# A change to a kernel

A Trainium2 kernel in raw Bass. Each change is traced through the code before it is run; then its result is given, and at the end why.

## The inputs

The reference program's inputs, by name, type and shape:

~~~text
x: float32 [64, 64, 256]
cond_1024: float32 [64, 256]
mask_Bx1x1xS_ff0: float32 [64, 1, 1, 64]
L0_cond_c_attn_w: float32 [256, 768]
L0_cond_c_attn_b: float32 [768]
L0_cond_c_proj_w: float32 [256, 256]
L0_cond_c_proj_b: float32 [256]
L0_cond_uk_w: float32 [256, 256]
L0_cond_uk_b: float32 [256]
L0_cond_uv_w: float32 [256, 256]
L0_cond_uv_b: float32 [256]
L0_attn_Wq: float32 [256, 256]
L0_attn_bq: float32 [256]
L0_attn_Wk: float32 [256, 256]
L0_attn_bk: float32 [256]
L0_attn_Wv: float32 [256, 256]
L0_attn_bv: float32 [256]
L0_attn_gamma: float32 [256]
L0_attn_beta: float32 [256]
L0_cond2_Wx: float32 [256, 1024]
L0_cond2_Wh: float32 [256, 1024]
L0_cond2_b: float32 [1024]
L0_ffn_w_gate: float32 [704, 256]
L0_ffn_w_up: float32 [704, 256]
L0_ffn_w_down: float32 [256, 704]
~~~

## The kernel

This version passes the check below. Parts that the changes do not touch are left out, as marked.

~~~python
from contextlib import ExitStack
import concourse.bass as bass
from concourse import mybir
from concourse.alu_op_type import AluOpType as ALU
F32 = mybir.dt.float32
F16 = mybir.dt.float16
BF16 = mybir.dt.bfloat16
ACT = mybir.ActivationFunctionType
AX = mybir.AxisListType
B = 64
S = 64
D = 256
H = 16
HD = D // H
FF = 704
BLK = 16
P = 128
C = D // P
NT = B * S // P
KEYS = S + 1
# ... lines 21 to 27 left out
BIAS_C = sum(n for _, n, _ in BIASES)
W_A = 32.0
W_P = 32.0
W_L = 16.0
# ... lines 32 to 45 left out
class Tile:
    def __init__(self, loop, b):
        self.loop, self.b, self.parity = loop, b, b % 2
    def number(self):
        return self.b if self.loop is None else self.loop * 2 + self.b
    def pair(self):
        return self.b // 2 if self.loop is None else self.loop + self.b // 2
    def count(self, nth=1, per=1, back=0):
        c = per * (self.b - back) + nth
        return c if self.loop is None else self.loop * (2 * per) + c
    def pair_count(self, back=0):
        c = 16 * (self.b // 2 - back + 1)
        return c if self.loop is None else self.loop * 16 + c
def after(eng, sem, value):
    if isinstance(value, int) and value <= 0:
        return
    eng.wait_ge(sem, value)
def pipeline(eng, depth, step, first=4):
    last = NT - 2
    def at(n):
        step([Tile(None, n - k) if 0 <= n - k < NT else None for k in range(depth)])
    for n in range(first):
        at(n)
    with eng.Fori(0, (last - first) // 2) as loop:
        for odd in range(2):
            step([Tile(loop, first + odd - k) for k in range(depth)])
    for n in range(last, NT + depth - 1):
# ... lines 73 to 77 left out
class Fp4:
    STEPS = 6
    SCALED = 4
    def __init__(self, sb, name, n, room=None, small=None):
        self.n = n
        self.amax, self.inverse = small or (sb(f"{name}_amax", [P, n // BLK]), sb(f"{name}_inverse", [P, n // BLK]))
        self.scale = sb(f"{name}_scale", [P, n // BLK])
        self.value, self.magnet = room or (sb(f"{name}_value", [P, n]), sb(f"{name}_magnet", [P, n], BF16))
    def magnitude(self, act, n):
        return act.activation(self.magnet[:, 0:n], self.value[:, 0:n], ACT.Abs, scale=MAGIC)
    def round(self, dve, src, n, work, count, magnet_ready, ready_count, steps=range(1, STEPS + 1)):
# ... lines 89 to 91 left out
        run = {
            1: lambda: dve.tensor_reduce(self.amax[:, 0:nb], src, AX.X, ALU.max, apply_absolute_value=True),
            2: lambda: dve.tensor_scalar(self.scale[:, 0:nb], self.amax[:, 0:nb], 1.0 / 6.0, 1e-12, ALU.mult, ALU.max),
            3: lambda: dve.reciprocal(self.inverse[:, 0:nb], self.scale[:, 0:nb]),
            4: lambda: dve.scalar_tensor_tensor(out=blocks(self.value, n), in0=src, scalar=NUDGE,
                                                in1=spread(self.inverse, n), op0=ALU.mult, op1=ALU.mult),
            5: lambda: dve.scalar_tensor_tensor(out=v, in0=mag, scalar=1.25 * MAGIC, in1=v, op0=ALU.max, op1=ALU.subtract),
            6: lambda: dve.scalar_tensor_tensor(out=v, in0=mag, scalar=1.25 * MAGIC, in1=v, op0=ALU.max, op1=ALU.subtract),
        }
        for k in steps:
            if k > 1:
                dve.wait_ge(work, count(k - 1))
            if k == self.SCALED + 1:
                dve.wait_ge(magnet_ready, ready_count)
            run[k]().then_inc(work, 1)
def build(nc, inp, out):
    with ExitStack() as ctx:
        program(nc, ctx, inp, out)
def program(nc, ctx, inp, out):
    (x, cond, mask, attn_w, attn_b, proj_w, proj_b, uk_w, uk_b, uv_w, uv_b, wq, bq, wk, bk, wv, bv,
     gamma, beta, lstm_wx, lstm_wh, lstm_b, w_gate, w_up, w_down, x_columns) = inp
    def sb(name, shape, dt=F32):
        return ctx.enter_context(nc.sbuf_tensor(name, shape, dt))
    def sem(name):
        return ctx.enter_context(nc.semaphore(name))
    pair01 = ctx.enter_context(nc.psum_tensor("bank01", [P, 2 * 512], F32))
    bank2 = ctx.enter_context(nc.psum_tensor("bank2", [P, 512], F32))
    bank = [pair01[:, 0:512], pair01[:, 512:1024], bank2[:, :]]
    wide = ctx.enter_context(nc.psum_tensor("bank345", [P, 3 * 512], F32))
    bank += [wide[:, 512 * i:512 * i + 512] for i in range(3)]
    pair67 = ctx.enter_context(nc.psum_tensor("bank67", [P, 2 * 512], F32))
    bank += [pair67[:, 0:512], pair67[:, 512:1024]]
    o_ps = [bank[4 + e][:, 0:2 * (HD + 1) * (H // 2)].rearrange("p (h m n) -> p h m n", m=2, n=HD + 1) for e in range(2)]
    o_wide = wide[:, 512:1536].rearrange("p (e n) -> p e n", e=2)
    o_part = lambda m, n: o_wide[:, :, 0:2 * (HD + 1) * (H // 2)].rearrange("p e (h m n) -> p e h m n", m=2, n=HD + 1)[:, :, :, m, 0:n]
# ... lines 127 to 133 stand in the diff
    x1_steps = x1_dram.rearrange("(b s) d -> s b d", s=S)
    out_steps = out.rearrange("b s d -> s b d")
    bias_dram = nc.dram_tensor("bias_rows", (3, 3 * D + 3 * D + G4), BF16, kind="Internal").ap()
    vimg_dram = nc.dram_tensor("image_values", (B, H * (HD + 1)), F32, kind="Internal").ap()
    vimg_sides = vimg_dram.rearrange("(n e) c -> e n c", e=2)
    ident = sb("ident", [P, P])
    ident16 = sb("ident16", [P, P], F16)
    head_mask = sb("head_mask", [P, P])
    head_col = sb("head_col", [P, P // HD])
    causal = sb("causal", [P, KEYS])
    ones_bf = sb("ones_bf", [96, P], BF16)
    neg_half = sb("neg_half", [P, 1])
    eps_ln = sb("eps_ln", [P, 1])
    x1T_all = sb("x1T16", [P, 2, C, B, S], F16)
    x1T16 = [x1T_all[:, i] for i in range(2)]
    x1T_room = [t.rearrange("p c b s -> p (c b s)").bitcast(F32) for t in x1T16]
    bias_cols = sb("bias_cols", [P, BIAS_C])
    bias_part = sb("bias_part", [P, 3, BIAS_C], BF16)
    bias_rows = sb("bias_rows_sb", [96, 6 * D], BF16)
    bias_bf = {"attn": bias_rows[:, 0:3 * D], "proj": bias_rows[:, 3 * D:4 * D], "kv2": bias_rows[:, 4 * D:6 * D],
               "lstm": sb("lstm_b_bf", [96, 2, 4, P], BF16)}
    attn16 = sb("attn16", [P, 2, C, 3 * D], F16)
    proj16 = sb("proj16", [P, 2, C, D], F16)
    lin16 = sb("lin16", [P, 2, C, 3 * D], F16)
    wx16 = sb("wx16", [P, 2, C, G4], F16)
    wh16 = sb("wh16", [P, 2, C, G4], F16)
    gu16 = sb("gu16", [P, 2, C, 2 * FF], F16)
    dn16 = sb("dn16", [P, 2, FFC, D], F16)
    img_wT = sb("img_wT", [P, C, 2 * D])
# ... lines 163 to 172 left out
    x_in = sb("x_in", [P, C, 2 * P])
# ... lines 174 to 177 left out
    vimg_in = sb("vimg_in", [P, 2, H, HD + 1])
    o_img = sb("o_img", [P, 2, H, HD + 1])
    add_mask = sb("add_mask", [P, NT, KEYS])
    prob = sb("prob", [P, H, KEYS])
    row_max = sb("row_max", [P, H])
    p16 = sb("p16", [P, H, 2, S], F16)
# ... lines 184 to 187 left out
    onT16 = sb("onT16", [P, 2, D], F16)
# ... lines 189 to 191 left out
    k2 = sb("k2", [P, D])
    v2 = sb("v2", [P, C, P + 2])
# ... lines 194 to 206 left out
    x_res = sb("x_res", [P, 2, D])
# ... lines 208 to 216 left out
    lstm_bias_rows = x_in.rearrange("p c r -> p (c r)")
# ... lines 218 to 225 left out
    xqT16 = sb("xqT16", [P, C, 2, P], F16)
    h_coarse = sb("h_coarse", [P, FF // BLK], BF16)
    h_fine = sb("h_fine", [P, FF // BLK])
    one_h = sb("one_h", [P, FF // BLK])
    hqT16 = sb("hqT16", [P, 2, 2, FFC, P], F16)
    ffn_room = sb("ffn_room", [P, 3 * FFC * D])
    at = 0
    ffn = []
    for n in (FF, FF, FF, FF, FFC * P, 2 * D, 2 * D):
        ffn.append(ffn_room[:, at:at + n])
        at += n
    gate_sig, silu, up_rows, hid, hq = ffn[0:5]
    hq_split = hq.bitcast(F16).rearrange("p (a n) -> p a n", a=2)
    x1_res, out_rows = [a.rearrange("p (q d) -> p q d", q=2) for a in ffn[5:7]]
    fp4_w = {k: Fp4(sb, f"w_{k}", FFC * D, (ffn_room[:, FFC * D * i:FFC * D * (i + 1)],
                                            hqT16[:, 0].rearrange("p a k n -> p (a k n)").bitcast(BF16)))
             for i, k in enumerate(FP4_JOBS)}
    names = """ident_zero v16_zero consts_pool consts_dve w_ps w_hi w_done bias_work bias_stored split_hi scaled_w ffn_ps ffn_hi ffn_done
        cond_ps img_ps img_work kimg_ps vimg_ready vimg_stored setup_done quant_w
        xT_hi xT_lo qk_ps qkv_ps qk_hi qk_again qk_split v_hi v_lo kimg_in
        mask_ready scores_ps masked max_ready shifted probs p_hi p_lo img_part pv_ps sp_passed pe_passed dve_passed
        o_copied o_seeded o_sums o_added o_norm onT_ps onT_hi onT_lo y_ps y_sb yT_ps yT_hi yT_lo q2_ps q2_sb kv2_ps k2_sb v2_sb
        kv_ps kv_masked ctx_ps den_ready den_inv ctx_div resid stats_ready mean_ready var_ready
        rstd_ready neg_ready offset_ready z_ready zg_ready xb_ready x1_ready x1_hi x1_lo x1T_in
        bias_in gates_ps sig_if sig_o tanh_g i_g cell_ready tanh_c h_ready h_hi h_lo
        hT_ps magnet_w magnet_x magnet_h up_sb quant_x xq_ready xq_hi xq_lo b_passed b_zero gate_ps up_ps gate_sig_ready gate_done hid_ready
        quant_h h_parts hq_hi hq_lo down_ps out_ready""".split()
    s = {name: sem(name) for name in names}
# ... lines 254 to 260 stand in the diff
    qkT_in = sem("qkT_in")
    pT_in = [sem(f"pT_in{e}") for e in range(2)]
    x1_loaded = [sem(f"x1_loaded{i}") for i in range(2)]
    out_stored = [sem(f"out_stored{i}") for i in range(2)]
    w_loaded = {k: sem(f"w_loaded_{k}") for k in ("img_b",) +
                ("attn", "proj", "wx", "wh", "wq", "wk", "wv", "uk", "uv", "gate", "up", "down", "small", "cond", "bias_cols", "lstm_rows",
                 "bias")}
    block = ctx.enter_context(nc.Block())
    rows = lambda w: w.rearrange("(c p) n -> p c n", p=P)
    JOBS = ["attn", "uk", "uv", "proj", "wq", "wk", "wv"]
    prob_room = prob[:, :, :].rearrange("p h k -> p (h k)")
    raw_of = {"attn": x1T_room[0][:, 0:6 * D], "proj": x1T_room[0][:, 6 * D:8 * D],
              "wq": x1T_room[0][:, 8 * D:10 * D], "wk": x1T_room[0][:, 10 * D:12 * D],
              "wv": x1T_room[0][:, 12 * D:14 * D], "wx": x1T_room[1][:, 0:2 * G4], "wh": x1T_room[1][:, 2 * G4:4 * G4],
              "uk": prob_room[:, 0:2 * D], "uv": prob_room[:, 2 * D:4 * D]}
    for k in FP4_JOBS:
        raw_of[k] = fp4_w[k].value
    def raw(k, c, n):
        return raw_of[k][:, 0:c * n].rearrange("p (c n) -> p c n", c=c)
    def units(k):
        if k in ("attn", "proj"):
            t, f, n = {"attn": (attn16, W_A, 3 * D), "proj": (proj16, W_P, D)}[k]
            return [([], raw(k, C, n), t[:, 0], t[:, 1], f)]
        found = []
        if k in ("wq", "wk", "wv", "uk", "uv"):
            src = raw(k, C, D)
            ps = lambda bk: bk.rearrange("p (c n) -> p c n", c=C)
            tr = lambda bk: [(ps(bk)[:, c, P * o:P * o + P], src[:, o, P * c:P * c + P]) for c in range(C) for o in range(C)]
            if k in ("uk", "uv"):
                at = D * ("uk", "uv").index(k)
                found.append((tr, ps, img_wT[:, :, at:at + D], None, 1.0))
            else:
                at = D * ("wq", "wk", "wv").index(k)
                found.append((tr, ps, lin16[:, 0, :, at:at + D], lin16[:, 1, :, at:at + D], W_L))
# ... lines 295 to 328 left out
    def unit_source(eng, k, u, i_ps):
        if i_ps is None:
# ... lines 331 to 334 left out
    def ffn_units(t4, place):
        return FFN_AT.get((t4.b, place), []) if t4 and t4.loop is None else []
    FFN_AT = {(NT - 2, "outer"): range(0, 2), (NT - 2, "heads"): range(2, 4), (NT - 1, "outer"): range(4, 6),
              (NT - 1, "ctx"): range(6, 8), (NT - 1, "mean"): range(8, 10), (NT - 1, "end"): range(10, 12)}
    SCALE_AT = {1: "down", 3: "gate", 5: "up"}
    parts3 = ((0, 0), (0, 1), (1, 0))
    def mask_count(t):
        c = 32 * (t.b // 2 + 1)
        return c if t.loop is None else t.loop * 32 + c
    def hold(eng, sem, value, passed):
        if isinstance(value, int) and value <= 0:
            return
        eng.wait_ge(sem, value)
        eng.sem_inc(s[passed], 1)
    def halves(t, e):
        return t[:, 8 * e:8 * e + 8].rearrange("p (r s) n -> p s r n", s=2)
    def out_count(t):
        c = 32 * (t.b // 2)
        return c if t.loop is None else t.loop * 32 + c
    def x_of(t):
        return x_in[:, :, P * t.parity:P * t.parity + P]
    def x_part(t, part):
        return xT16[:, t.parity, part, :].rearrange("p (c r) -> p c r", c=C)
# ... lines 358 to 360 left out
    def _(sp):
# ... lines 362 to 370 left out
        for (name, n, _), b in zip(BIASES, (attn_b, proj_b, bk, bv, lstm_b)):
# ... lines 372 to 375 left out
        sp.dma_start(img_b[:, 0:D], uk_b.partition_broadcast(B)).then_inc(w_loaded["img_b"], 16)
        sp.dma_start(img_b[:, D:2 * D], uv_b.partition_broadcast(B)).then_inc(w_loaded["img_b"], 16)
        sp.wait_ge(s["bias_work"], 8)
        at = 0
        for name, n, row in BIASES:
            sp.dma_start(bias_dram[:, row:row + P * n].rearrange("i (p c) -> p i c", c=n),
                         bias_part[:, :, at:at + n], allow_slow_non_contiguous=True).then_inc(s["bias_stored"], 16)
            at += n
        sp.dma_start(x_in[:, :, :], x_cols_pairs[0]).then_inc(x_loaded, 16)
        sp.dma_start(gamma_sb[:, :], gamma.partition_broadcast(P)).then_inc(small, 16)
        sp.dma_start(beta_sb[:, :], beta.partition_broadcast(P)).then_inc(small, 16)
        sp.dma_start(bq_sb[:, :], bq.rearrange("(c p) -> p c", p=P),
                     allow_slow_non_contiguous=True).then_inc(small, 16)
        sp.wait_ge(s["bias_stored"], 16 * len(BIASES))
        for i in range(3):
            sp.dma_start(bias_rows[32 * i:32 * i + 1, :], bias_dram[i:i + 1, 0:6 * D]).then_inc(w_loaded["bias"], 16)
            sp.dma_start(bias_bf["lstm"][32 * i:32 * i + 1, :, :, :],
                         bias_dram[i:i + 1, 6 * D:].rearrange("o (j h u) -> o h j u", j=4, h=2)).then_inc(w_loaded["bias"], 16)
        for b in range(2):
            sp.dma_start(add_mask[64 * b:64 * b + 64, :, 0:S], mask_sides[b].partition_broadcast(S)).then_inc(mask_loaded, 16)
        def late_loads():
            sp.dma_start(raw("down", C, FF), rows(w_down)).then_inc(w_loaded["down"], 16)
            sp.dma_start(raw("wx", C, G4), rows(lstm_wx)).then_inc(w_loaded["wx"], 16)
            sp.dma_start(raw("wh", C, G4), rows(lstm_wh)).then_inc(w_loaded["wh"], 16)
            sp.wait_ge(s["consts_dve"], 1)
            for k, w in (("gate", w_gate), ("up", w_up)):
                sp.dma_start(raw(k, FFC, D)[:, 0:FFC - 1, :],
                             w[0:P * (FFC - 1), :].rearrange("(c p) n -> p c n", p=P)).then_inc(w_loaded[k], 16)
                sp.dma_start(raw(k, FFC, D)[0:FFR, FFC - 1, :], w[P * (FFC - 1):FF, :]).then_inc(w_loaded[k], 16)
        def probs_turn(t, e):
            hold(sp, s["p_lo"], t.count(e + 1, 2), "sp_passed")
# ... lines 407 to 427 stand in the diff
                hold(sp, s["scores_ps"], t1.count(2, 2, back=1), "sp_passed")
                for b in range(2):
                    r = slice(64 * b, 64 * b + 64)
                    sp.dma_start_transpose(qkT[:, b, :, 0:S], qk16[r].rearrange("p h s d -> p (h s d)")).then_inc(qkT_in, 16)
                if t1.loop is None and t1.b == 0:
# ... lines 433 to 448 stand in the diff
            sp.dma_start(lstm_bias_rows[B * h:B * h + B, :].rearrange("p (j u) -> p j u", j=4),
                         lstm_b.rearrange("(j h u) -> h j u", j=4, h=2)[h].partition_broadcast(B)).then_inc(w_loaded["lstm_rows"], 16)
        for q in range(2):
            sp.wait_ge(x1_stored[q], 16 * NT // 2)
        def step(tiles):
            _, t2, _, t4, t5 = tiles
            if t4:
                q = t4.parity
                after(sp, s["out_ready"], t4.count(back=2))
                if t4.loop is None and t4.b == 0:
                    sp.wait_ge(s["ffn_done"], len(ffn_plan))
                    sp.wait_ge(s["b_zero"], 1)
                for e in range(2):
                    sp.dma_start(x1_res[64 * e:64 * e + 64, q, :], x1_steps[t4.number() * 2 + e]).then_inc(x1_loaded[q], 16)
            if t2:
                hold(sp, s["xq_lo"], t2.count(), "b_passed")
                hold(sp, s["up_ps"], t2.count(back=1), "b_passed")
                for c in range(C):
                    sp.dma_start_transpose(xqT16[:, c, :, :].rearrange("p a (e b) -> p (a e) b", e=2),
                                           xq_split[64 * c:64 * c + 64, :, :].rearrange("p a n -> p (a n)")).then_inc(xqT_in, 16)
            if t4:
                for a, ready in enumerate(("hq_hi", "hq_lo")):
                    hold(sp, s[ready], t4.count(), "b_passed")
                    hold(sp, s["down_ps"], t4.count(back=2), "b_passed")
                    sp.dma_start_transpose(hqT16[:, q, a], hq_split[:, a]).then_inc(hqT_in[a], 16)
            if t5:
                q = t5.parity
                sp.wait_ge(s["out_ready"], t5.count())
                for e in range(2):
                    sp.dma_start(out_steps[t5.number() * 2 + e], out_rows[64 * e:64 * e + 64, q, :]).then_inc(out_stored[q], 16)
        pipeline(sp, 5, step, first=6)
        for q in range(2):
            sp.wait_ge(out_stored[q], 16 * NT)
    @block.gpsimd
    def _(pool):
# ... lines 484 to 499 left out
        c = causal[0:S, 0:S]
        pool.affine_select(out=c, in_=c, compare_op=ALU.is_ge, fill=MASK_OUT * SCORE, base=0,
                           pattern=[[-1, S]], channel_multiplier=1).then_inc(s["ident_zero"], 1)
# ... lines 503 to 511 left out
            pool.tensor_tensor(prob[:, r, :], prob[:, r, :], row_max[:, r, None].to_broadcast([P, 8, KEYS]),
                               ALU.subtract).then_inc(s["shifted"], 1)
        def probs_lo(t, e):
            r = slice(8 * e, 8 * e + 8)
            pool.wait_ge(s["p_hi"], t.count(e + 1, 2))
            pool.tensor_tensor(p16[:, r, 1, :], prob[:, r, 0:S], p16[:, r, 0, :], ALU.subtract).then_inc(s["p_lo"], 1)
        def image_part(t, e):
            pool.wait_ge(s["probs"], t.count(e + 1, 2))
            if e == 0:
                pool.wait_ge(vimg_loaded, t.count(per=32, nth=32))
                after(pool, s["o_seeded"], t.count(back=2))
            weight = prob[:, 8 * e:8 * e + 8, S:KEYS].rearrange("p (s r) k -> p s r k", s=2)
            pool.tensor_tensor(halves(o_img[:, t.parity], e), halves(vimg_in[:, t.parity], e), weight.to_broadcast([P, 2, 4, HD + 1]),
                               ALU.mult).then_inc(s["img_part"], 1)
        def step(tiles):
            t1, t2, _, t4, t5 = tiles
            if t2:
                shift(t2, 0)
            if t1:
                after(pool, s["scores_ps"], t1.count(2, 2, back=1))
                pool.tensor_copy(qkT[:, :, H // 2:H, S:KEYS].rearrange("p b g o -> p g (b o)"),
                                 kimgT[:, :, bass.ds(t1.number() * 2, 2)]).then_inc(s["kimg_in"], 1)
            if t5:
                pool.wait_ge(s["mean_ready"], t5.count())
                after(pool, s["rstd_ready"], t5.count(back=1))
                after(pool, s["z_ready"], t5.count(back=1))
                pool.tensor_tensor(var_eps[:, :], mean_var[:, 1:2], eps_ln[:, :], ALU.add).then_inc(s["var_ready"], 1)
                pool.wait_ge(s["var_ready"], t5.count())
                pool.tensor_tensor(rstd[:, :], var_eps[:, :], neg_half[:, :], ALU.pow).then_inc(s["rstd_ready"], 1)
# ... lines 541 to 553 stand in the diff
                after(pool, x1_stored[t5.parity], t5.pair_count(back=1))
# ... lines 555 to 561 stand in the diff
                    k = SCALE_AT[t4.b]
                    f, n = FP4_JOBS.index(k), N_FP4[k]
                    pool.wait_ge(s["quant_w"], Fp4.STEPS * (f + 1))
                    pool.tensor_tensor(blocks(fp4_w[k].value, n), blocks(fp4_w[k].value, n), spread(fp4_w[k].scale, n),
                                       ALU.mult).then_inc(s["scaled_w"], 1)
                pool.wait_ge(s["ctx_div"], t4.count())
                pool.wait_ge(s["y_sb"], t4.count())
                after(pool, s["z_ready"], t4.count(back=1))
                pool.tensor_tensor(res_rows[:, :], ctx_rows[:, :], y_rows[:, t4.parity, :], ALU.add).then_inc(s["resid"], 1)
        pipeline(pool, 5, step, first=10)
        def step(tiles):
            t1, t2, _, t4 = tiles
            if t2:
                pool.wait_ge(s["quant_x"], t2.count(Fp4.STEPS, Fp4.STEPS))
                after(pool, s["xq_lo"], t2.count(back=1))
                pool.tensor_tensor(blocks(xq, D), blocks(fp4_x.value, D), spread(fp4_x.scale, D),
                                   ALU.mult).then_inc(s["xq_ready"], 1)
            if t4:
                pool.wait_ge(s["quant_h"], t4.count(2, Fp4.STEPS))
                after(pool, s["hq_hi"], t4.count(back=1))
                after(pool, s["hq_lo"], t4.count(back=1))
                pool.tensor_tensor(h_coarse[:, :], fp4_h.scale[:, :], one_h[:, :], ALU.mult).then_inc(s["h_parts"], 1)
                pool.wait_ge(s["h_parts"], t4.count(1, 2))
                pool.tensor_tensor(h_fine[:, :], fp4_h.scale[:, :], h_coarse[:, :], ALU.subtract).then_inc(s["h_parts"], 1)
                pool.wait_ge(s["quant_h"], t4.count(Fp4.STEPS, Fp4.STEPS))
                if t2:
                    pool.wait_ge(s["xq_lo"], t2.count())
                after(pool, hqT_in[0], t4.count(per=16, nth=16, back=1))
                pool.tensor_tensor(blocks(hq_split[:, 0], FF), blocks(fp4_h.value, FF), spread(h_coarse, FF),
                                   ALU.mult).then_inc(s["hq_hi"], 1)
                pool.wait_ge(s["h_parts"], t4.count(2, 2))
                after(pool, hqT_in[1], t4.count(per=16, nth=16, back=1))
# ... lines 594 to 599 left out
    def _(pe):
# ... lines 601 to 605 left out
        ps_units = [p for p in plan if p[3] is not None]
# ... lines 607 to 634 left out
        def bias(dst, name, lo, hi):
            pe.matmul(dst, ones_bf[:, :], bias_bf[name][:, lo:hi], start=True, stop=False, skip_group_check=True)
        def qk(t):
            pe.wait_ge(s["xT_lo"], t.count())
            if t.loop is None and t.b == 0:
# ... lines 640 to 645 left out
            product(bank[2], lambda a, c: xT16[:, t.parity, a, P * c:P * c + P], lambda b, c: attn16[:, b, c, 0:2 * D], False)\
                .then_inc(s["qk_ps"], 1)
        def v_twice(t, h):
# ... lines 649 to 652 left out
            for c in range(C):
                for a, b in parts3:
                    for copy in range(2):
                        last = pe.matmul(bank[3][64 * copy:64 * copy + 64, D * h:D * h + D],
                                         xT16[:, t.parity, a, P * c + 64 * h:P * c + 64 * h + 64], attn16[:, b, c, 2 * D:3 * D],
# ... lines 658 to 660 left out
        def scores(t, e):
            if e == 0:
                hold(pe, qkT_in, t.count(per=32, nth=32), "pe_passed")
                hold(pe, s["kimg_in"], t.count(), "pe_passed")
            hold(pe, s["masked"], t.count(e, 2), "pe_passed")
            for g in range(4):
                for b in range(2):
                    for side in range(2):
                        r, q = slice(64 * side, 64 * side + 64), slice(64 * b, 64 * b + 64)
                        last = pe.matmul(bank[side][q, KEYS * g:KEYS * g + KEYS], qkT[r, b, 4 * e + g, 0:S],
                                         qkT[r, b, H // 2 + 4 * e + g, 0:KEYS], start=True, stop=True, skip_group_check=True)
            last.then_inc(s["scores_ps"], 1)
        def attend(t, e):
            pe.wait_ge(pT_in[e], t.count(per=16, nth=16))
# ... lines 675 to 677 left out
            for side in range(2):
                for r in range(4):
                    for b in range(2):
                        q = slice(64 * b, 64 * b + 64)
                        last = pe.matmul(o_ps[e][q, 2 * r + side, :, :], pT[:, 8 * e + 4 * side + r, q],
                                         v16[:, t.parity, b, :, 8 * e + 2 * r + side, 0:HD + 1], start=True, stop=True,
# ... lines 684 to 690 left out
        def project(t):
            pe.wait_ge(s["onT_lo"], t.count())
            bias(bank[6][:, 0:D], "proj", 0, D)
            product(bank[6][:, 0:D], lambda a, c: onT16[:, a, P * c:P * c + P], lambda b, c: proj16[:, b, c, :],
                    False).then_inc(s["y_ps"], 1)
# ... lines 696 to 702 left out
        def linear_kv(t):
            bias(bank[6], "kv2", 0, 2 * D)
            product(bank[6], lambda a, c: yT16[:, a, P * c:P * c + P], lambda b, c: lin16[:, b, c, D:3 * D],
                    False).then_inc(s["kv2_ps"], 1)
        def outer(t):
            for q in ("k2_sb", "v2_sb", "q2_sb"):
                pe.wait_ge(s[q], t.count())
            for m in range(C):
                for b in range(2):
                    r = slice(64 * b, 64 * b + 64)
                    last = pe.matmul(bank[7 - b][:, (P + 2) * m:(P + 2) * (m + 1)], k2[r, P * m:P * m + P], v2[r, m, :],
                                     start=True, stop=True, skip_group_check=True)
            last.then_inc(s["kv_ps"], 1)
# ... lines 716 to 724 left out
        def ffn_transpose(t4, place):
            for i in ffn_units(t4, place):
                if i == 0:
                    pe.wait_ge(s["scaled_w"], len(FP4_JOBS))
                    pe.wait_ge(s["o_norm"], NT)
# ... lines 730 to 745 left out
        def lstm_products(t, e, chunks=range(C)):
            at = t.number() * 2 + e
# ... lines 748 to 762 left out
        def step(tiles):
            t1, t2, t3, t4, t5 = tiles
# ... lines 765 to 779 left out
            if t3:
                if t2:
                    pe.wait_ge(s["masked"], t2.count(2, 2))
                rows_transpose(t3, bank[0], o_rows[:, :, :].rearrange("p h d -> p (h d)"), "o_norm", "onT_ps")
# ... lines 784 to 795 left out
            if t3:
                rows_transpose(t3, bank[6][:, D:2 * D], y_rows[:, t3.parity, :], "y_sb", "yT_ps")
# ... lines 798 to 807 left out
        def gate_up(t, part):
            if part == 0:
                pe.wait_ge(xqT_in, t.count(per=32, nth=32))
# ... lines 811 to 818 left out
        def h_transpose(t, e):
            pe.wait_ge(s["h_ready"], t.count(e + 1, 2))
            pe.transpose(bank[6][:, P * e:P * e + P], h_rows[:, t.parity, e, :], ident[:, :]).then_inc(s["hT_ps"], 1)
        def down(t):
            dst = bank[7][:, 0:D]
            after(pe, s["out_ready"], t.count(back=1))
            for part, pairs in ((0, ((0, 0), (0, 1))), (1, ((1, 0),))):
                pe.wait_ge(hqT_in[part], t.count(per=16, nth=16))
                for k in range(FFC):
                    for a, m in pairs:
                        last = pe.matmul(dst, hqT16[:, t.parity, a, k, :], dn16[:, m, k, :], start=k == 0 and (a, m) == (0, 0),
                                         stop=k == FFC - 1 and a == 1, skip_group_check=True)
            last.then_inc(s["down_ps"], 1)
        pe.wait_ge(s["x1T_in"], 16 * NT)
        pe.wait_ge(s["ffn_done"], len(ffn_plan))
        lstm_products(Tile(None, 0), 0).then_inc(s["gates_ps"], 1)
        def step(tiles):
            t1, _, t3, _, t5 = tiles
# ... lines 837 to 851 left out
            if t1 and t1.b < NT - 1:
# ... lines 853 to 856 left out
            if t1 and t1.b < NT - 1:
                lstm_products(Tile(None, t1.b + 1), 0, [1])
        for n in range(NT + 4):
            step([Tile(None, n - k) if 0 <= n - k < NT else None for k in range(5)])
    @block.scalar
    def _(act):
        for k, u, i, i_ps in plan:
            src = unit_source(act, k, u, i_ps)
            if u[3] is None:
                continue
            act.activation(u[2], src, ACT.Copy, scale=u[4]).then_inc(s["w_hi"], 1)
        def split_hi(k, dst):
            loaded(act, k)
            act.activation(dst[:, 0], raw(k, C, G4), ACT.Copy).then_inc(s["split_hi"], 1)
# ... lines 871 to 875 left out
        def chore(t, place):
            if t and t.loop is None and (t.b, place) in chores:
                chores[t.b, place]()
        def x_hi(t):
            act.wait_ge(x_loaded, t.pair_count())
            after(act, s["qkv_ps"], t.count(back=2))
            act.copy(x_part(t, 0), x_of(t)).then_inc(s["xT_hi"], 1)
        def hi(t, dst, src, ready, done, free=None):
            act.wait_ge(s[ready], t.count())
            if free:
                after(act, s[free], t.count(back=1))
            act.copy(dst, src).then_inc(s[done], 1)
        def exp(t, e):
            act.wait_ge(s["shifted"], t.count(e + 1, 2))
            r = slice(8 * e, 8 * e + 8)
            act.activation(prob[:, r, :], prob[:, r, :], ACT.Exp, scale=1.0 / SCORE).then_inc(s["probs"], 1)
        def probs_hi(t, e):
            r = slice(8 * e, 8 * e + 8)
            act.wait_ge(s["probs"], t.count(e + 1, 2))
            after(act, pT_in[e], t.count(per=16, nth=16, back=1))
            act.copy(p16[:, r, 0, :], prob[:, r, 0:S]).then_inc(s["p_hi"], 1)
        def ffn_hi(t4, *places):
            for i in [i for place in places for i in ffn_units(t4, place)]:
                act.wait_ge(s["ffn_ps"], i + 1)
                _, ps, dst, _, factor = ffn_plan[i]
                act.activation(dst, ps(bank[FFN_BANKS[i % len(FFN_BANKS)]]), ACT.Copy, scale=factor).then_inc(s["ffn_hi"], 1)
        def step(tiles):
            t1, t2, t3, t4, t5 = tiles
            if t1 and (t1.loop is not None or t1.b < NT - 1):
                x_hi(Tile(t1.loop, t1.b + 1))
            if t1:
                act.wait_ge(s["qk_ps"], t1.count())
                after(act, qkT_in, t1.count(per=32, nth=32, back=1))
                act.copy(qk16[:, :, 0, :], bank[2].rearrange("p (h d) -> p h d", d=HD)).then_inc(s["qk_hi"], 1)
                act.wait_ge(s["qk_hi"], t1.count())
                act.copy(qk16[:, 0:H, 1, :], qk16[:, 0:H, 0, :])
                act.copy(qk16[:, H:, 2, :], qk16[:, H:, 0, :]).then_inc(s["qk_again"], 1)
            chore(t1, 0)
            if t4:
                act.wait_ge(s["q2_ps"], t4.count())
                after(act, s["ctx_ps"], t4.count(back=1))
                for m in range(C):
                    last = act.activation(q2T[:, m, :], bank[7][:, D + P * m:D + P * m + P], ACT.Relu,
                                          bias=bq_sb[:, m:m + 1], scale=1.0 / W_L)
                last.then_inc(s["q2_sb"], 1)
            if t2:
                exp(t2, 0)
            if t3:
# ... lines 924 to 954 stand in the diff
                act.copy(v16[:, t1.parity, :, 0, :, 0:HD], bank[3].rearrange("p (b h d) -> p b h d", b=2, d=HD))\
                    .then_inc(s["v_hi"], 1)
            ffn_hi(t4, "heads", "ctx")
            chore(t1, 1)
            if t3:
                act.wait_ge(s["y_ps"], t3.count())
# ... lines 961 to 966 stand in the diff
                after(act, s["x1T_in"], t5.count(per=16, nth=16, back=1))
                act.copy(x1_split[:, 0, :], x1_rows[:, t5.parity, :]).then_inc(s["x1_hi"], 1)
            ffn_hi(t4, "mean")
            if t5:
                if not t4:
                    ffn_hi(t5, "end")
        x_hi(Tile(None, 0))
        pipeline(act, 5, step, first=10)
        act.activation(warm[:, :], eps_ln[:, :], ACT.Sigmoid)
        def lstm_gates(t, e):
            g = bank[e]
            act.wait_ge(s["gates_ps"], t.count(e + 1, 2))
            after(act, s["h_ready"], t.count(e, 2))
            act.activation(sig[:, 0:4 * B], g[:, 0:4 * B], ACT.Sigmoid).then_inc(s["sig_if"], 1)
            act.activation(tan_g[:, :], g[:, 6 * B:8 * B], ACT.Tanh).then_inc(s["tanh_g"], 1)
            act.activation(sig[:, 4 * B:6 * B], g[:, 4 * B:6 * B], ACT.Sigmoid).then_inc(s["sig_o"], 1)
        def lstm_tanh(t, e):
            act.wait_ge(s["cell_ready"], t.count(e + 1, 2))
            act.activation(tan_c[e], cell[:, :], ACT.Tanh).then_inc(s["tanh_c"], 1)
        def lstm_hi(t, e):
            act.wait_ge(s["hT_ps"], t.count(e + 1, 2))
            act.copy(h16[:, 0, :, :].rearrange("p c b -> p (c b)"), bank[6][:, P * e:P * e + P]).then_inc(s["h_hi"], 1)
        def lstm_bias(t, e):
            if t.loop is None and t.b == NT - 1:
                return
            if t.loop is None and t.b == 0 and e == 0:
                act.wait_ge(w_loaded["lstm_rows"], 16 * 2)
            act.wait_ge(s["h_ready"], t.count(e + 1, 2))
            act.copy(bank[e], lstm_bias_rows).then_inc(s["bias_in"], 1)
        def step(tiles):
            t1, t2, t3, t4 = tiles
# ... lines 998 to 1008 left out
            if t3:
                act.wait_ge(s["gate_ps"], t3.count())
                after(act, s["gate_done"], t3.count(back=1))
                act.activation(gate_sig[:, :], wide[:, 0:FF], ACT.Sigmoid, scale=1.0 / W_G).then_inc(s["gate_sig_ready"], 1)
            if t2:
                act.wait_ge(s["xq_ready"], t2.count())
                after(act, xqT_in, t2.count(per=32, nth=32, back=1))
# ... lines 1016 to 1025 left out
    def _(dve):
# ... lines 1027 to 1032 left out
        dve.memset(v2[:, :, P:P + 2], 1.0)
        dve.memset(cell[:, :], 0.0)
        dve.memset(one_h[:, :], 1.0)
        dve.memset(add_mask[:, :, S:KEYS], 0.0)
# ... lines 1037 to 1067 left out
        for (name, n, _), factor in zip(BIASES, (W_A, W_P, W_L, W_L, 1.0)):
# ... lines 1069 to 1079 left out
        for k, u, i, i_ps in plan:
            src = unit_source(dve, k, u, i_ps)
            if u[3] is None:
# ... lines 1083 to 1096 left out
        dve.tensor_copy(causal[S:P, :], causal[0:S, :]).then_inc(s["v16_zero"], 1)
# ... lines 1098 to 1117 left out
        def chore(t, half):
            if t and t.loop is None:
# ... lines 1120 to 1124 left out
        def x_lo(t):
            after(dve, s["qkv_ps"], t.count(back=2))
            lo(t, x_part(t, 1), x_of(t), x_part(t, 0), "xT_hi", "xT_lo")
        def masked(t, e):
            if e == 0 and t.loop is None and t.b == 0:
# ... lines 1130 to 1132 left out
            after(dve, s["img_part"], t.count(e + 1, 2, back=1))
            for side in range(2):
                at = 8 * e + 4 * side
                last = dve.tensor_tensor(prob[:, at:at + 4, :],
                                         bank[side][:, 0:4 * KEYS].rearrange("p (r k) -> p r k", k=KEYS),
                                         add_mask[:, bass.ds(t.number(), 1), :].to_broadcast([P, 4, KEYS]), ALU.add)
# ... lines 1139 to 1144 left out
        def passed(sem, value):
            hold(dve, sem, value, "dve_passed")
        def ffn_lo(t4, place):
            for i in ffn_units(t4, place):
                dve.wait_ge(s["ffn_hi"], i + 1)
                _, ps, high, dst, factor = ffn_plan[i]
                lo_part(dve, dst, ps(bank[FFN_BANKS[i % len(FFN_BANKS)]]), factor, high).then_inc(s["ffn_done"], 1)
        def step(tiles):
            t1, t2, t3, t4, t5, t6 = tiles
            ctx_ps = bank[7][:, 0:C * (P + P // HD)].rearrange("p (m n) -> p m n", m=C)
            if t1 and (t1.loop is not None or t1.b < NT - 1):
                x_lo(Tile(t1.loop, t1.b + 1))
# ... lines 1157 to 1174 left out
            if t6:
                dve.wait_ge(s["x1_hi"], t6.count())
                dve.tensor_tensor(x1_split[:, 1, :], x1_rows[:, t6.parity, :], x1_split[:, 0, :], ALU.subtract)\
                    .then_inc(s["x1_lo"], 1)
            if t3:
                dve.wait_ge(s["o_copied"], t3.count())
                dve.wait_ge(s["img_part"], t3.count(2, 2))
                dve.tensor_tensor(o_part(0, HD + 1), o_part(0, HD + 1), by_bank(o_img[:, t3.parity]), ALU.add)\
# ... lines 1183 to 1188 left out
                after(dve, s["onT_ps"], t3.count(back=1))
                dve.tensor_tensor(by_bank(o_rows[:, :, :]), o_part(0, HD),
                                  by_bank(o_rec[:, :, None].to_broadcast([P, H, HD])), ALU.mult).then_inc(s["o_norm"], 1)
            if t4:
                dve.wait_ge(s["kv_ps"], t4.count())
# ... lines 1194 to 1199 left out
            if t3:
                lo(t3, onT16[:, 1, :], bank[0][:, 0:D], onT16[:, 0, :], "onT_hi", "onT_lo")
# ... lines 1202 to 1217 left out
            if t1:
                dve.wait_ge(s["v_hi"], t1.count())
                dve.tensor_tensor(v16[:, t1.parity, :, 1, :, 0:HD], bank[3].rearrange("p (b h d) -> p b h d", b=2, d=HD),
                                  v16[:, t1.parity, :, 0, :, 0:HD], ALU.subtract).then_inc(s["v_lo"], 1)
            if t1:
                if t1.loop is None and t1.b == 0:
                    dve.wait_ge(mask_loaded, 16 * 2)
                    dve.scalar_tensor_tensor(out=add_mask[:, :, 0:S], in0=add_mask[:, :, 0:S], scalar=SCORE,
                                             in1=causal[:, None, 0:S].to_broadcast([P, NT, S]), op0=ALU.mult, op1=ALU.add)\
# ... lines 1227 to 1250 left out
        def lstm_h(t, e):
# ... lines 1252 to 1254 left out
            dve.tensor_tensor(h_rows[:, t.parity, e, :], sig[:, 4 * B:6 * B], tan_c[e], ALU.mult).then_inc(s["h_ready"], 1)
# ... lines 1256 to 1262 left out
        def quant_x(t, steps):
            fp4_x.round(dve, h_rows[:, t.parity, :, :].rearrange("p e u -> p (e u)"), D, s["quant_x"], lambda k: t.count(k, K), s["magnet_x"], t.count(), steps)
        def store_rows(t):
            q = t.parity
# ... lines 1267 to 1271 left out
        def step(tiles):
            t1, t2, t3, t4, t5 = tiles
# ... lines 1274 to 1319 left out
def kernel(**inputs):
# ... lines 1321 to 1325 left out
    inputs["x_columns"] = np.asarray(inputs["x"]).reshape(B * S, D).T
# ... lines 1327 to 1330 left out
    out = nc.dram_tensor("out", (B, S, D), F32, kind="ExternalOutput").ap()
    build(nc, args, out)
    return run_bass_kernel_spmd(nc, [arrays], core_ids=[0]).results[0]["out"]
~~~

## The check

Each version is built for the chip and then run in the instruction-level simulator with its race detector on. The run must end, and the outputs must be finite and agree with the reference within bounds. A version can fail by a data race, a semaphore race, a deadlock, NaN or inf, wrong values, a read of memory that it has not written, or a refusal by the build. The simulator fills memory that was never written with NaN and refuses most reads of bytes that still belong to an earlier tile.

## Change 1, to the kernel above

~~~diff
--- before.py
+++ after.py
@@ -127,7 +127,7 @@
     o_total = o_wide[:, :, 0:2 * (HD + 1) * (H // 2)].rearrange("p e (h m n) -> p e h m n", m=2, n=HD + 1)[:, :, :, 0, HD]
     by_bank = lambda t: t.rearrange("p (e h) d -> p e h d", e=2)
     x_cols_pairs = x_columns.rearrange("(c p) (n r) -> n p c r", p=P, r=2 * P)
-    x_pairs = x.rearrange("b s d -> (b s) d").rearrange("(n j p) d -> n p j d", j=2, p=P)
+    x_rows_tiles = x.rearrange("b s d -> (b s) d").rearrange("(n p) d -> n p d", p=P)
     mask_sides = mask.rearrange("(n e) u v s -> e n (u v s)", e=2)
     x1_dram = nc.dram_tensor("x1_rows", (B * S, D), F32, kind="Internal").ap()
     x1_tiles = x1_dram.rearrange("(n p) d -> n p d", p=P)
@@ -254,7 +254,7 @@
     x_loaded = sem("x_loaded")
     mask_loaded = sem("mask_loaded")
     vimg_loaded = sem("vimg_loaded")
-    xres_loaded = sem("xres_loaded")
+    xres_loaded = [sem(f"xres_loaded{i}") for i in range(2)]
     hqT_in = [sem(f"hqT_in{i}") for i in range(2)]
     xqT_in = sem("xqT_in")
     x1_stored = [sem(f"x1_stored{i}") for i in range(2)]
@@ -407,21 +407,8 @@
             hold(sp, s["pv_ps"], t.count(e + 1, 2, back=1), "sp_passed")
             r = slice(8 * e, 8 * e + 8)
             sp.dma_start_transpose(pT[:, r, :], p16[:, r].rearrange("p h i k -> p (h i k)")).then_inc(pT_in[e], 16)
-        def image_values(t):
-            hold(sp, s["img_part"], t.count(2, 2, back=2), "sp_passed")
-            for b in range(2):
-                sp.dma_start(vimg_in[64 * b:64 * b + 64, t.parity].rearrange("p h c -> p (h c)"),
-                             vimg_sides[b][t.number()].partition_broadcast(S)).then_inc(vimg_loaded, 16)
         def step(tiles):
-            t1, t2, _, t4, _, t6 = tiles
-            if t1 and (t1.loop is not None or t1.b > 0):
-                image_values(t1)
-            if t4 and t4.parity == 0:
-                after(sp, s["xb_ready"], t4.count(back=1))
-                sp.dma_start(x_res[:, :, :], x_pairs[t4.pair()]).then_inc(xres_loaded, 16)
-            if t1 and t1.parity == 0 and (t1.loop is not None or t1.b < NT - 2):
-                sp.wait_ge(s["xT_lo"], t1.count(2))
-                sp.dma_start(x_in[:, :, :], x_cols_pairs[t1.pair() + 1]).then_inc(x_loaded, 16)
+            t1, t2, _, _, _, t6 = tiles
             if t1:
                 hold(sp, s["qk_again"], t1.count(), "sp_passed")
                 hold(sp, s["qk_split"], t1.count(), "sp_passed")
@@ -433,16 +420,17 @@
                     sp.wait_ge(s["vimg_ready"], 1)
                     sp.dma_start(vimg_dram, vimg_rows[:, :, :].rearrange("b h c -> b (h c)")).then_inc(s["vimg_stored"], 16)
                     sp.wait_ge(s["vimg_stored"], 16)
-                    image_values(t1)
                     late_loads()
+            if t2:
+                probs_turn(t2, 0)
             if t6:
                 hold(sp, s["x1_lo"], t6.count(), "sp_passed")
                 sp.dma_start_transpose(x1T_all[:, :, :, bass.ds(t6.number() * 2, 2), :].rearrange("p i c b s -> p (i c) (b s)"),
                                        x1_split[:, :, :].rearrange("p i d -> p (i d)")).then_inc(s["x1T_in"], 16)
+            if t2:
+                probs_turn(t2, 1)
+            if t6:
                 sp.dma_start(x1_tiles[t6.number()], x1_rows[:, t6.parity, :]).then_inc(x1_stored[t6.parity], 16)
-            if t2:
-                probs_turn(t2, 0)
-                probs_turn(t2, 1)
         pipeline(sp, 6, step, first=10)
         sp.wait_ge(s["xT_lo"], NT)
         for h in range(2):
@@ -541,13 +529,13 @@
             if t2:
                 image_part(t2, 0)
                 shift(t2, 1)
+            if t2:
+                probs_lo(t2, 0)
+                image_part(t2, 1)
+                probs_lo(t2, 1)
             if t5:
                 pool.wait_ge(s["z_ready"], t5.count())
                 pool.tensor_tensor(zg_rows[:, :], z_rows[:, :], gamma_sb[:, :], ALU.mult).then_inc(s["zg_ready"], 1)
-            if t2:
-                probs_lo(t2, 0)
-                image_part(t2, 1)
-                probs_lo(t2, 1)
             if t5:
                 pool.wait_ge(s["zg_ready"], t5.count())
                 pool.wait_ge(s["xb_ready"], t5.count())
@@ -555,7 +543,7 @@
                 after(pool, s["x1_lo"], t5.count(back=2))
                 pool.tensor_tensor(x1_rows[:, t5.parity, :], zg_rows[:, :], xb_rows[:, :], ALU.add).then_inc(s["x1_ready"], 1)
             if t4:
-                pool.wait_ge(xres_loaded, t4.pair_count())
+                pool.wait_ge(xres_loaded[t4.parity], t4.pair_count())
                 after(pool, s["x1_ready"], t4.count(back=1))
                 pool.tensor_tensor(xb_rows[:, :], x_res[:, t4.parity, :], beta_sb[:, :], ALU.add).then_inc(s["xb_ready"], 1)
                 if t4.loop is None and t4.b in SCALE_AT:
@@ -924,31 +912,31 @@
                 after(act, s["o_added"], t3.count(back=1))
                 act.wait_ge(s["pv_ps"], t3.count(2, 2))
                 act.copy(by_bank(o_sum[:, :, :]), o_part(1, HD)).then_inc(s["o_copied"], 1)
-            if t4:
-                act.wait_ge(s["kv2_ps"], t4.count())
-                after(act, s["kv_ps"], t4.count(back=1))
-                act.activation(k2[:, :], bank[6][:, 0:D], ACT.Relu, scale=1.0 / W_L).then_inc(s["k2_sb"], 1)
-                act.activation(v2[:, :, 0:P], bank[6][:, D:2 * D].rearrange("p (c n) -> p c n", c=C), ACT.Copy,
-                               scale=1.0 / W_L).then_inc(s["v2_sb"], 1)
+            if t2:
+                probs_hi(t2, 0)
             if t5:
                 act.wait_ge(s["mean_ready"], t5.count())
                 act.activation(neg_mean[:, :], mean_var[:, 0:1], ACT.Copy, scale=-1.0).then_inc(s["neg_ready"], 1)
                 act.wait_ge(s["neg_ready"], t5.count())
                 act.wait_ge(s["rstd_ready"], t5.count())
                 act.activation(offset[:, :], neg_mean[:, :], ACT.Copy, scale=rstd[:, 0:1]).then_inc(s["offset_ready"], 1)
+            if t4:
+                act.wait_ge(s["kv2_ps"], t4.count())
+                after(act, s["kv_ps"], t4.count(back=1))
+                act.activation(k2[:, :], bank[6][:, 0:D], ACT.Relu, scale=1.0 / W_L).then_inc(s["k2_sb"], 1)
+                act.activation(v2[:, :, 0:P], bank[6][:, D:2 * D].rearrange("p (c n) -> p c n", c=C), ACT.Copy,
+                               scale=1.0 / W_L).then_inc(s["v2_sb"], 1)
+            if t2:
+                exp(t2, 1)
+                probs_hi(t2, 1)
+            if t3:
+                hi(t3, onT16[:, 0, :], bank[0][:, 0:D], "onT_ps", "onT_hi", "y_ps")
+            if t5:
                 act.wait_ge(s["offset_ready"], t5.count())
                 after(act, s["zg_ready"], t5.count(back=1))
                 act.activation(z_rows[:, :], res_rows[:, :], ACT.Identity, bias=offset[:, 0:1], scale=rstd[:, 0:1])\
                     .then_inc(s["z_ready"], 1)
-            if t2:
-                probs_hi(t2, 0)
-            if t3:
-                hi(t3, onT16[:, 0, :], bank[0][:, 0:D], "onT_ps", "onT_hi", "y_ps")
-            if t2:
-                exp(t2, 1)
             ffn_hi(t4, "outer")
-            if t2:
-                probs_hi(t2, 1)
             if t1:
                 act.wait_ge(s["qkv_ps"], t1.count())
                 after(act, s["pv_ps"], t1.count(2, 2, back=2))
@@ -961,6 +949,20 @@
                 after(act, s["resid"], t3.count(back=2))
                 after(act, s["yT_ps"], t3.count(back=1))
                 act.activation(y_rows[:, t3.parity, :], bank[6][:, 0:D], ACT.Copy, scale=1.0 / W_P).then_inc(s["y_sb"], 1)
+            if t1 and t1.parity == 0 and (t1.loop is not None or t1.b < NT - 2):
+                act.wait_ge(s["xT_lo"], t1.count(2))
+                act.dma_start(x_in[:, :, :], x_cols_pairs[t1.pair() + 1]).then_inc(x_loaded, 16)
+            if t3:
+                after(act, s["xb_ready"], t3.count(back=2))
+                act.dma_start(x_res[:, t3.parity, :], x_rows_tiles[t3.number()]).then_inc(xres_loaded[t3.parity], 16)
+            if t1:
+                if t1.loop is None and t1.b == 0:
+                    act.wait_ge(s["vimg_stored"], 16)
+                after(act, s["img_part"], t1.count(2, 2, back=2))
+                for b in range(2):
+                    act.dma_start(vimg_in[64 * b:64 * b + 64, t1.parity].rearrange("p h c -> p (h c)"),
+                                  vimg_sides[b][t1.number()].partition_broadcast(S)).then_inc(vimg_loaded, 16)
+            if t3:
                 hi(t3, yT16[:, 0, :], bank[6][:, D:2 * D], "yT_ps", "yT_hi", "kv2_ps")
             if t5:
                 act.wait_ge(s["x1_ready"], t5.count())
~~~

### Trace

1. The hunks, in order.
 - `x_pairs` becomes `x_rows_tiles`, shape [n, p, d], one 128-row tile per index.
 - `xres_loaded` becomes two semaphores, one per parity.
 - SP loses `image_values` and the loads of `x_res` and `x_in`. Its order becomes `probs_turn(t2, 0)`, x1T transpose (t6), `probs_turn(t2, 1)`, x1 store (t6).
 - Pool does `probs_lo` and `image_part(t2, 1)` before the `zg_rows` multiply.
 - Pool's `xb_rows` add waits on `xres_loaded[t4.parity]`.
 - ACT is reordered: `probs_hi(t2, 0)`, t5 mean and offset, t4 k2/v2, `exp(t2, 1)`, `probs_hi(t2, 1)`, `onT16` (t3), z (t5).
 - ACT issues the `x_in`, `x_res` and `vimg_in` loads after `y_rows`, before the `yT16` copy.

2. `x_in`. Do the wait and the counts still fit? The load follows `act.wait_ge(s["xT_lo"], t1.count(2))`. For tile 0 the value is 2: `x_lo(1)` is done, and `lo` waited for `xT_hi` of tile 1, so both readers of both halves have finished. SP loaded pair 0 (`x_loaded` = 16); ACT loads `x_cols_pairs[1]`, giving 32. `x_hi` of tile 2 in step 1 waits `pair_count` = 16*(1+1) = 32. In the loop, `first=10`: trip 0 with t1.b = 10 loads pair 6; trip 9 loads pair 9+5+1 = 15, the last. In the tail t1.b = 30 fails `< NT - 2`. Only one load is outstanding, because the next waits for its consumers. DVE does `x_lo(t1+1)` at the start of its step, and ACT's `x_hi` for it also opens ACT's step, so the wait cannot close a cycle. SP's later write of `lstm_bias_rows` over `x_in` keeps `sp.wait_ge(s["xT_lo"], NT)`, which implies that every load landed and was read.

3. `x_res`. ACT loads tile t3 into half `t3.parity` after `xb_ready` reaches `t3.count(back=2)`. Tiles 0 and 1 give -1 and 0, which `after` skips; nothing has used those halves. Tile 2 waits 1: Pool's add for tile 0, the last reader of half 0. Tile 12 waits 11. Tile 31 waits 30. Each half receives 16 per visit, and Pool waits `pair_count`: 16 for tiles 0 and 1 on their own semaphores, 32 for 2 and 3, and 256 for 30 and 31 (16*16). The source `x_rows_tiles[t3.number()]` and destination are both [128, 256]. Two loads of different parity may be in flight together; the Trainium skill's page on DMA says in-flight transfers should each have their own semaphore, and the split gives that.

4. `vimg_in`. The source is DRAM that SP writes with `vimg_stored`. At t1.b = 0 ACT does `act.wait_ge(s["vimg_stored"], 16)`, and later loads follow on ACT, so the source is ordered. Reuse: `img_part` reaches `2*(b-2)+2`; tiles 0 and 1 give -2 and 0, tile 2 gives 2 (both halves of tile 0), tile 20 gives 38. Pool waits `t.count(per=32, nth=32)`, 32 for tile 0 and 64 for tile 1, matching two DMAs of 16 each.

5. Both parities of `vimg_in` share `vimg_loaded`. Can tile 1's increments satisfy the wait for tile 0? ACT issues tile 1's load late in step 1, after `exp(t2, 1)` of tile 0, which waits `shifted` for (0, 1). Pool does `image_part(t2, 0)` before `shift(t2, 1)`, and `image_part` waits `vimg_loaded` 32. So tile 1's load is issued only after the wait at 32 was met by tile 0's two transfers. The same chain holds at every trip, so the counts cannot mix.

6. Start-up: can ACT's wait for `vimg_stored` block its own producer? SP reaches the store after `qk_again`, `qk_split`, its two transposes and `vimg_ready`. ACT raises `qk_again` early in step 0. The lines that raise `vimg_ready` are left out; the printed ACT chores of step 0 precede the wait. SP's `late_loads` follow the store and need nothing from ACT's later code. No printed cycle appears.

7. Steady-state cycle, step n. ACT `probs_hi(t2, 0)` needs `probs` from its own `exp(t2, 0)` and `pT_in[0]` of the previous tile. The offset then needs `rstd_ready` (t5), which Pool produces before `image_part(t2, 0)` from `mean_ready` (t5). DVE's lines for the statistics are left out. Does ACT's new order, offset before k2, need kv work of t4? Pool needs `mean_ready`, `scores_ps` of t2 and earlier-step signals on printed lines, so no printed edge closes it. `exp(t2, 1)` needs Pool's `shift(t2, 1)`, after `image_part(t2, 0)`, satisfied by `exp(t2, 0)`. Pool's `probs_lo(t2, 1)` needs `p_hi` second half, which ACT gives before z; Pool's `zg_rows` waits z after that. The two engines run in the same sense.

8. SP order. `probs_turn(t2, 0)` waits `p_lo` first half, available before Pool reaches zg. The x1T transpose waits `x1_lo` of tile n-5, from `x1_hi` in ACT's step n-1. ACT's `x1_hi` (tile n-4) waits `x1T_in` of tile n-5, behind SP's `probs_turn(t2, 0)`, whose `p_hi` ACT raised earlier in the step. Pool's `x1_rows` write for tile n-4 waits the store of tile n-6, made in SP's step n-1. All edges point backwards. The store now sits after `probs_turn(t2, 1)`, still behind the `x1_lo` hold and thus behind `x1_ready`.

9. Data hazards of ACT's order. k2/v2 read bank 6; `project(t3)` writes bank 6 only after `onT_lo`, which follows `onT_hi`, issued after k2/v2 on ACT. The skill's page on PSUM says ACT's queue is strict FIFO. z moves later: `res_rows` is overwritten only after `z_ready` (back=1), `rstd` likewise, and `z_rows` is guarded by `zg_ready` (back=1). `neg_mean` and `offset` have their own waits before use. Removed SP waits all belonged to the removed loads.

10. Legality. DMA from ACT is HWDGE, as the skill's page on DMA states; these are plain same-dtype copies with the same access patterns as SP had. Transposes all remain on SP, so no second transpose stream arises. One semaphore is added.

11. Weighing. The riskiest new access is ACT's `vimg_in` load with its shared semaphore; `after(act, s["img_part"], t1.count(2, 2, back=2))` guards the bytes, and the `exp(t2, 1)` to `shift(t2, 1)` chain separates the counts. The remaining doubt is the unseen DVE order around the mean and `vimg_ready`, which could hide a deadlock. The forecast is a pass.

Verdict before the run: it passes the check (chance of passing: 82 in 100).

### Result

The version passed the check.

## Why change 1 passed

A near version failed with a semaphore race:

~~~text
SemaphoreRace: Activation (I-7980) increments semaphore 219:xres_loaded from 496 to 512 and is not ordered after Pool (I-1274)'s wait for it >= 496, which can be met by Activation (I-7938) (incremented it to 496) and also by this update: on hardware the wait may pass after either.
~~~

From that version to this one:

~~~diff
--- before.py
+++ after.py
@@ -128,5 +128,5 @@
     by_bank = lambda t: t.rearrange("p (e h) d -> p e h d", e=2)
     x_cols_pairs = x_columns.rearrange("(c p) (n r) -> n p c r", p=P, r=2 * P)
-    x_pairs = x.rearrange("b s d -> (b s) d").rearrange("(n j p) d -> n p j d", j=2, p=P)
+    x_rows_tiles = x.rearrange("b s d -> (b s) d").rearrange("(n p) d -> n p d", p=P)
     mask_sides = mask.rearrange("(n e) u v s -> e n (u v s)", e=2)
     x1_dram = nc.dram_tensor("x1_rows", (B * S, D), F32, kind="Internal").ap()
@@ -255,5 +255,5 @@
     mask_loaded = sem("mask_loaded")
     vimg_loaded = sem("vimg_loaded")
-    xres_loaded = sem("xres_loaded")
+    xres_loaded = [sem(f"xres_loaded{i}") for i in range(2)]
     hqT_in = [sem(f"hqT_in{i}") for i in range(2)]
     xqT_in = sem("xqT_in")
@@ -544,5 +544,5 @@
                 pool.tensor_tensor(x1_rows[:, t5.parity, :], zg_rows[:, :], xb_rows[:, :], ALU.add).then_inc(s["x1_ready"], 1)
             if t4:
-                pool.wait_ge(xres_loaded, t4.count(per=16, nth=16))
+                pool.wait_ge(xres_loaded[t4.parity], t4.pair_count())
                 after(pool, s["x1_ready"], t4.count(back=1))
                 pool.tensor_tensor(xb_rows[:, :], x_res[:, t4.parity, :], beta_sb[:, :], ALU.add).then_inc(s["xb_ready"], 1)
@@ -953,10 +953,7 @@
                 act.wait_ge(s["xT_lo"], t1.count(2))
                 act.dma_start(x_in[:, :, :], x_cols_pairs[t1.pair() + 1]).then_inc(x_loaded, 16)
-            if t3 and t3.parity == 0:
+            if t3:
                 after(act, s["xb_ready"], t3.count(back=2))
-                act.dma_start(x_res[:, t3.parity:t3.parity + 1, :], x_pairs[t3.pair()][:, 0:1]).then_inc(xres_loaded, 16)
-            if t3 and t3.parity == 1:
-                after(act, s["xb_ready"], t3.count(back=2))
-                act.dma_start(x_res[:, t3.parity:t3.parity + 1, :], x_pairs[t3.pair()][:, 1:2]).then_inc(xres_loaded, 16)
+                act.dma_start(x_res[:, t3.parity, :], x_rows_tiles[t3.number()]).then_inc(xres_loaded[t3.parity], 16)
             if t1:
                 if t1.loop is None and t1.b == 0:
~~~

The easiest place to break was the pair of `x_res` halves, since ACT may have two of these loads in flight. `after(act, s["xb_ready"], t3.count(back=2))` holds a load only until Pool's add two tiles earlier, so tile 31's load waits for 30, the add of tile 29. It may therefore start before Pool's wait for tile 30.

The near version counted both halves on one `xres_loaded`: tile 30's wait was 16 * 31 = 496, and tile 31's load raised 496 to 512. Those are the numbers in the message: the later increments could help meet the earlier wait.

Here `xres_loaded[t3.parity]` and `pool.wait_ge(xres_loaded[t4.parity], t4.pair_count())` keep them apart: tiles 30 and 31 each wait for 256 on their own semaphore. The next load on the same semaphore is two tiles later, and the `xb_ready` wait puts it behind the Pool add that follows the earlier wait. The rule comes from the message; the Trainium skill's page on DMA agrees, asking for one semaphore per in-flight slot. `vimg_loaded` can stay shared because `exp(t2, 1)` waits for a shift that Pool issues after its `vimg_loaded` wait.

On a chip. No chip run of this version is shown, and a pass in the simulator leaves that open.

The trace in hindsight. The forecast was right. Step 3 decided it: it recounted the `xb_ready` waits (-1, 0, 1, 11, 30) and the per-parity waits (16, 32, 256), and tied the split to overlapping loads. Step 5 closed the same question for `vimg_loaded`.

Step 10 is false in "the same access patterns as SP had": the `x_res` load went from `x_res[:, :, :]` with `x_pairs[t4.pair()]`, two tiles, to `x_res[:, t3.parity, :]` with `x_rows_tiles[t3.number()]`, one tile.

Steps 6 and 7 rested on left-out lines for `vimg_ready` and the DVE statistics. The pass settles in the simulator the deadlock doubts of those steps.

To carry over. When a two-tile load is split into per-half DMAs that may be in flight together, check whether the later load is issued only after the earlier load's wait, or only after the increments which that wait counts. If neither holds and each half is waited for alone, check that each half has its own semaphore and that the wait counts visits to that half.
